# A change to a kernel

A Trainium2 kernel in raw Bass. Each change is traced through the code before it is run; then its result is given, and at the end why.

## The inputs

The reference program's inputs, by name, type and shape:

~~~text
x: float32 [4, 256, 256]
ctx_2048: float32 [4, 256, 256]
mask_Bx1xS2_ff0: float32 [4, 1, 256]
L0_attn_Wq_w: float32 [256, 256]
L0_attn_Wdkv_w: float32 [64, 256]
L0_attn_Wuk_w: float32 [256, 64]
L0_attn_Wuv_w: float32 [256, 64]
L0_attn_Wo_w: float32 [256, 256]
L0_ffn_w_gate_up: float32 [2048, 256]
L0_ffn_w_proj: float32 [256, 1024]
~~~

## The kernel

This version passes the check below. Parts that the changes do not touch are left out, as marked.

~~~python
from contextlib import ExitStack
import numpy as np
import concourse.bass as bass
from concourse import mybir
F32 = mybir.dt.float32
F32R = mybir.dt.float32r
BF16 = mybir.dt.bfloat16
I32 = mybir.dt.int32
U16 = mybir.dt.uint16
ALU = mybir.AluOpType
ACT = mybir.ActivationFunctionType
AX_X = mybir.AxisListType.X
P = 128
B, T, C = 4, 256, 256
HEADS, HS, NL = 16, 16, 64
HID = 1024
QB = T // P
NT = B * QB
CC = C // P
PARTS = 3
Q_PART = (0, 0, 0, 1, 1, 2)
ROWS = HS * len(Q_PART)
MROWS = 2
VW = 32
SCALE = float(HS) ** -0.5
MASK = -3.0e38
LN_EPS = 1e-5
RMS_EPS = float(np.finfo(np.float32).eps)
FP8_MAX = 448.0
FP8_EPS = 1e-12
UP20 = float(2 ** 20)
MAGIC_MIN = 1.5 * 2.0 ** 14
EXPONENT, ONE_AND_HALF = 0x7F800000, 0x00400000
GROUP = 64
WCH = 512
NGU = 2 * HID // P * C // WCH
NWP = C // P * HID // WCH
NW = NGU + NWP
WG = WCH // GROUP
TERN = 257.0 / 512.0
PAIRS = HEADS // 2
NP_ = B * PAIRS
GROUPS = HEADS // 4
PTN = 5
HALF = 512
NJ = HID // P
RING = 3
HR = 3
FILLS = 12
def weight_steps():
    w = []
    for c in range(NW + 2):
        if c < NW:
            w += [("wA", c), ("wB", c), ("wC", c)]
        if 1 <= c <= NW:
            w.append(("wD", c - 1))
        if c >= 2:
            w.append(("wT", c - 2))
    return w
def steps():
    side = weight_steps()
    def some(n):
        taken = side[:n]
        del side[:n]
        return taken
    s = [("xT", 0), ("wqT",), ("wdT",), ("xT", 1), ("keT",), ("ckv", 0), ("proj", "q", 0), ("proj", "k", 0)]
    s += some(2) + [("xT", 2), ("ckv", 1), ("woT",)] + some(2) + [("proj", "q", 1), ("proj", "k", 1)]
    s += some(2) + [("veff",), ("xT", 3), ("ckv", 2), ("V", 0)] + some(2) + [("proj", "q", 2), ("proj", "k", 2)]
    s += some(2)
    fill = {1: [("ckv", 3)], 3: [("proj", "q", 3), ("proj", "k", 3)], 6: [("V", 1)], 8: [("V", 2)], 10: [("V", 3)]}
    for n in range(FILLS):
        s += [("S", 0, n)] + fill.get(n, []) + some(1)
    s += [("Ms", 0), ("M", 0), ("ctxmax",)] + some(4)
    for b in range(B):
        side += [("cq1", b), ("cq2", b), ("cq3", b)]
    fills = (3, 3, 2, 2, 2, 0, 0, 0)
    todo = {}
    def later(gp, *what):
        todo.setdefault(gp, []).extend(what)
    for gp in range(NP_ + 5):
        b, i = divmod(gp, PAIRS)
        s_steps = []
        if gp < NP_:
            s.append(("ST", gp))
            if b + 1 < B:
                n0 = sum(fills[:i])
                s_steps = [("S", b + 1, n) for n in range(n0, n0 + fills[i])]
        s += s_steps[:1] + some(1)
        if gp >= 3 and (gp - 3) % 2 == 0 and (gp - 3) // 2 < NP_ // 2:
            g = (gp - 3) // 2
            s.append(("PV", g))
            last = g == NP_ // 2 - 1
            later(gp + 1, ("YT", g), ("res", g))
            if g % GROUPS == GROUPS - 1:
                n = g // GROUPS
                if n < B - 1:
                    later(gp + 3, ("sta", n), ("rs", n))
                    later(gp + 5, ("nrm", n))
                    later(gp + 6, ("xb", n))
                else:
                    later(gp + 1, ("sta", n), ("rs", n), ("nrm", n), ("xb", n))
        s += s_steps[1:2] + some(0 if b + 1 < B and i < 5 else 2) + s_steps[2:]
        if b + 1 < B and i in (4, 5):
            s.append(("Ms" if i == 4 else "M", b + 1))
        s += todo.pop(gp, [])
    assert not side and not todo
    s.append(("amax",))
    s += [("q2", 0), ("tq", 0), ("q2", 1), ("xa", 0), ("rs2", 0), ("tq", 1), ("n2", 0), ("xa", 1), ("rs2", 1), ("tx", 0), ("n2", 1), ("tx", 1)]
    late = {0: [("q2a", 2), ("q2b", 2)], 1: [("q2c", 2), ("q2a", 3)], 2: [("tq", 2), ("q2b", 3)], 3: [("xa", 2), ("rs2", 2), ("q2c", 3)],
            4: [("n2", 2), ("tq", 3)], 5: [("tx", 2), ("xa", 3), ("rs2", 3)], 6: [("n2", 3)], 7: [("tx", 3)],
            NJ + 1: [("rms", 0)], NJ + 3: [("ln3a", 0)], NJ + 4: [("ln3b", 0), ("ln3a", 1)], NJ + 5: [("ln3b", 1), ("ln3a", 2)],
            NJ + 6: [("ln3b", 2), ("ln3a", 3)], NJ + 7: [("ln3b", 3)]}
    for u in range(2 * NJ + 2):
        if u < 2 * NJ:
            s.append(("gu", u))
        if u >= 2:
            s.append(("pr", u - 2))
        s += late.get(u, [])
    s += [("rms", 1)]
    for n in range(4, 9):
        s += [("ln3a", n)] * (n < 8) + [("ln3b", n - 1)] * (n > 4)
    return s
STEPS = steps()
def plan_banks():
    uses, last, full = {}, [None] * 8, [0] * 8
    ring_a = ring = 0
    for st in STEPS:
        kind = st[0]
        fulls = 2 if kind in ("PV", "ctxmax", "amax") else 1
        if kind in ("xT", "wqT", "wdT", "keT", "ckv", "proj", "woT", "veff", "V"):
            bank, ring_a = ring_a % 6, ring_a + 1
        elif kind in ("ctxmax", "S", "M", "wT", "amax", "tq", "xa", "tx"):
            bank, ring = 6 + ring % 2, ring + 1
        elif kind in ("ST", "gu"):
            bank = 2 * (st[1] % 2)
        elif kind == "PV":
            bank = 4 + st[1] % 2
        elif kind == "rms":
            bank = 0
        else:
            continue
        banks = [bank, bank + 1] if kind in ("ST", "gu") else [bank]
        before = [last[k] for k in banks if last[k]]
        uses[st] = {"bank": bank, "before": sorted(set(before), key=before.index),
                    "full": [full[bank] + n + 1 for n in range(fulls)]}
        for k in banks:
            last[k] = st
        full[bank] += fulls
    for half in range(2):
        banks = [4 + 2 * half, 5 + 2 * half]
        uses[("out", half)] = {"bank": banks[0], "before": [last[k] for k in banks]}
    return uses
USES = plan_banks()
def layer(nc, x, ctx_in, bias, wq, wdkv, wuk, wuv, wo, wgu, wp, out):
    with ExitStack() as stack:
        def sb(name, shape, dt=F32):
            return stack.enter_context(nc.sbuf_tensor(name, shape, dt))
        def sem(name):
            return stack.enter_context(nc.semaphore(name))
        bounce = {t: nc.dram_tensor(f"{t}_bounce", [B, PARTS, CC, P, T], BF16, kind="Internal").ap() for t in "qk"}
        x_tiles = x.rearrange("b (q p) c -> p (b q) c", p=P)
        out_tiles = out.rearrange("b (q p) c -> p (b q) c", p=P)
        with ExitStack() as first:
            def early(name, shape, dt=F32):
                return first.enter_context(nc.sbuf_tensor(name, shape, dt))
            wq_sb = early("wq_sb", [P, CC, C])
            wo_sb = early("wo_sb", [P, CC, C])
            wdkv_sb = early("wdkv_sb", [NL, C])
            wuk_sb = early("wuk_sb", [P, CC, NL])
            wuv_sb = early("wuv_sb", [P, CC, NL])
            wdT = early("wdT", [P, CC, NL])
            wqT = early("wqT", [P, CC, C])
            woT = early("woT", [P, CC, C])
            keT = early("keT", [NL, C])
            veff = early("veff", [NL, C])
            ckvT = early("ckvT", [NL, B * T])
        x1b = sb("x1b", [P, NT, C])
        qctx = sb("qctx", [P, B, CC, C], BF16)
        qxT = sb("qxT", [P, 2, CC, T], BF16)
        yT_sb = sb("yT_sb", [P, 2, T])
        sb("rest_of_early", [P, P])
        with ExitStack() as first:
            stacked = {t: first.enter_context(nc.sbuf_tensor(f"{t}_stacked", [ROWS + MROWS, RING, HEADS, T], BF16)) for t in "qk"}
        x2hi = sb("x2hi", [P, CC, B * T], F32R)
        x2lo = sb("x2lo", [P, CC, B * T], F32R)
        h_hi = sb("h_hi", [P, HR, HALF], F32R)
        h_lo = sb("h_lo", [P, HR, HALF], F32R)
        gate = sb("gate", [P, 2, HALF])
        h = sb("h", [P, 2, HALF])
        h_sq = sb("h_sq", [P, 2, HALF])
        sumsq = sb("sumsq", [P, 2, HALF])
        sb("rest_of_stacked", [P, (2 * HEADS * RING * T * 2 - 4 * (2 * CC * B * T + (2 * HR + 4 * 2) * HALF)) // 4])
        x_sb = sb("x_sb", [P, NT, C])
        ctx_sb = sb("ctx_sb", [P, B, CC, C])
        bias_sb = sb("bias_sb", [P, B, C])
        w_sb = sb("w_sb", [P, NW, WCH], BF16)
        ident = sb("ident", [P, P])
        ident_b = sb("ident_b", [P, P], BF16)
        mask_b = sb("mask_b", [P, P], BF16)
        maskT_b = sb("maskT_b", [P, P], BF16)
        ones = sb("ones", [P, P])
        minus_half = sb("minus_half", [P, NT])
        xT = sb("xT", [P, CC, B * T])
        parts = {t: sb(f"{t}_parts", [P, 2, PARTS, CC, T], BF16) for t in "qk"}
        rest = {t: sb(f"{t}_rest", [P, CC * T]) for t in "qk"}
        v_aug = sb("v_aug", [P, NT, HEADS, VW])
        neg_max = sb("neg_max", [P, B, QB, HEADS])
        neg_parts = sb("neg_parts", [P, B, QB, MROWS, HEADS], BF16)
        negT = sb("negT", [MROWS * HEADS, B, T], BF16)
        probs = sb("probs", [P, PTN, 6 * P])
        ones_b = probs[0:HEADS, 0, 0:RING * T // 2].bitcast(BF16)
        rden = sb("rden", [P, 2, QB, 4])
        y_sb = sb("y_sb", [P, NT, C])
        stats = sb("stats", [P, NT, 6])
# ... lines 215 to 222 left out
        inv = sb("inv", [P, 1])
        scaled = xT[:].rearrange("p c t -> p (c t)").rearrange("p (n v k) -> p n v k", n=2, v=2)
        magic = parts["q"][:].rearrange("p b n c t -> p (b n c t)").bitcast(F32)[:, 0:2 * CC * C].rearrange("p (n k) -> p n k", n=2)
        shifted = parts["k"][:].rearrange("p b n c t -> p (b n c t)").bitcast(F32)[:, 0:2 * CC * C].rearrange("p (n k) -> p n k", n=2)
# ... lines 227 to 241 left out
        psum = stack.enter_context(nc.psum_tensor("psum", [P, 8 * 512], F32))
        def bank(k, n=1):
            return psum[:, 512 * k:512 * (k + n)]
# ... lines 245 to 251 left out
        v_cleared = sem("v_cleared")
        evac = {n: sem(f"{n}_in_sbuf") for n in ("xT", "wqT", "wdT", "keT", "ckv", "woT", "veff", "V")}
        part_hi = sem("part_hi")
        part_lo = sem("part_lo")
# ... lines 256 to 312 left out
        def when_full(eng, st, n=0):
            u = USES[st]
            eng.wait_ge(full[u["bank"]], u["full"][n])
            return u["bank"]
        def last_reader(st):
            kind, n = st[0], st[-1]
            if kind in evac:
                return evac[kind], n + 1 if len(st) > 1 else 1
            return {
                "proj": lambda: (part_lo, 2 * n + 1 + "qk".index(st[1])),
                "ctxmax": lambda: (scale_step, 1),
                "amax": lambda: (scale_step, 6),
                "S": lambda: (max_done, FILLS * st[1] + n + 1),
                "M": lambda: (negT_done, n + 1),
                "ST": lambda: (exp_done, n + 1),
                "PV": lambda: (y_done, n + 1),
                "wT": lambda: (wT_done, n + 1),
                "tq": lambda: (qxT_done, n + 1),
                "xa": lambda: (z2_done, n + 1),
# ... lines 332 to 335 left out
        def take(eng, st):
            for before in USES[st]["before"]:
                eng.wait_ge(*last_reader(before))
            return USES[st]["bank"]
        tok = lambda b: slice(b * T, (b + 1) * T)
        @block.sync
        def _(sp):
# ... lines 343 to 351 left out
            for b in range(B):
# ... lines 353 to 356 left out
                if b >= RING:
                    last = USES[("ST", PAIRS * (b - RING + 1) - 1)]
                    sp.wait_ge(full[last["bank"]], last["full"][0])
                for t in "qk":
                    sp.wait_ge(bounced[t][b], 16)
                    rows = bounce[t][b].rearrange("n c p t -> n (c p t)").rearrange("n (s k) -> n s k", s=HS)
                    for part in range(PARTS):
                        first, n = Q_PART.index(part), Q_PART.count(part)
                        src = rows[0:n] if t == "k" else rows[part:part + 1].to_broadcast([n, HS, HEADS * T])
                        sp.dma_start(stacked[t][HS * first:HS * (first + n), b % RING].rearrange("r h t -> r (h t)"),
                                     src).then_inc(restacked[t][b], 16)
# ... lines 368 to 374 left out
        def _(pool):
            nc.gpsimd.memset(ident[:], 0.0).then_inc(const_raw, 1)
            pool.wait_ge(const_raw, 1)
            nc.gpsimd.affine_select(out=ident[:], in_=ident[:], compare_op=ALU.not_equal, fill=1.0, base=0,
                                    pattern=[[-1, P]], channel_multiplier=1).then_inc(ident_done, 1)
            nc.gpsimd.memset(ones_b, 1.0).then_inc(ones_b_done, 1)
# ... lines 381 to 383 left out
            pool.wait_ge(const_raw, 4)
            nc.gpsimd.affine_select(out=ident_b[:], in_=ident_b[:], compare_op=ALU.not_equal, fill=1.0, base=0,
                                    pattern=[[-1, P]], channel_multiplier=1).then_inc(const_done, 1)
            nc.gpsimd.affine_select(out=mask_b[:], in_=mask_b[:], compare_op=ALU.is_ge, fill=MASK, base=0,
                                    pattern=[[-1, P]], channel_multiplier=1).then_inc(const_done, 1)
            nc.gpsimd.affine_select(out=maskT_b[:], in_=maskT_b[:], compare_op=ALU.is_ge, fill=MASK, base=0,
                                    pattern=[[1, P]], channel_multiplier=-1).then_inc(const_done, 1)
            nc.gpsimd.memset(ones[:], 1.0).then_inc(const_done, 1)
# ... lines 392 to 403 left out
            def rsqrt_of(first, n):
                n_rs[0] += 1
                n_mv[0] += n
                pool.wait_ge(mv_done, n_mv[0])
                cols = slice(first, first + n)
                nc.gpsimd.tensor_scalar(var_eps[:, cols], meanvar[:, cols, 1], LN_EPS, None, ALU.add).then_inc(vare_done, 1)
                pool.wait_ge(vare_done, n_rs[0])
                nc.gpsimd.tensor_tensor(rstd[:, cols], var_eps[:, cols], minus_half[:, cols], ALU.pow).then_inc(rstd_done, 1)
            for st in STEPS:
                kind = st[0]
                if kind == "proj" and st[1] == "k":
                    b = st[2]
                    for n, t in enumerate("qk"):
# ... lines 417 to 429 left out
                elif kind == "res":
                    g = st[1]
                    b, hg = divmod(g, GROUPS)
                    pool.wait_ge(y_done, g + 1)
                    part = (slice(None), slice(2 * b, 2 * b + 2), slice(4 * HS * hg, 4 * HS * (hg + 1)))
# ... lines 435 to 450 left out
                elif kind == "pr":
                    half, j = divmod(st[1], NJ)
                    u = st[1]
                    if j == 0:
# ... lines 455 to 466 left out
        def _(act):
# ... lines 468 to 471 left out
            def copy_out(st, dst, src, done):
                when_full(act, st)
                nc.scalar.activation(dst, src, ACT.Copy).then_inc(done, 1)
            def tail_of_unit(act, u):
                act.wait_ge(h_done, u + 1)
                if u >= HR:
                    act.wait_ge(proj_read, u - HR + 1)
                nc.scalar.activation(h_hi[:, u % HR], h[:, u % 2], ACT.Copy).then_inc(hhi_done, 1)
                if u >= 2:
                    before, j = divmod(u - 2, NJ)
                    if j == NJ - 1:
                        when_full(act, ("rms", before))
                    else:
                        act.wait_ge(sumsq_done, NJ * before + j + 2)
                nc.scalar.activation(h_sq[:, u % 2], h[:, u % 2], ACT.Square).then_inc(hsq_done, 1)
            for st in STEPS:
                kind = st[0]
                k = USES[st]["bank"] if st in USES else None
                if kind == "xT":
                    copy_out(st, xT[:, :, tok(st[1])], bank(k).rearrange("p (c t) -> p c t", c=CC), evac["xT"])
                elif kind == "wqT":
                    copy_out(st, wqT[:].rearrange("p c (s h) -> p c s h", s=HS),
# ... lines 494 to 496 left out
                elif kind == "keT":
                    copy_out(st, keT[:].rearrange("p (s h) -> p s h", s=HS), bank(k)[0:NL, 0:C].rearrange("p (h s) -> p s h", s=HS), evac["keT"])
                elif kind == "veff":
                    copy_out(st, veff[:], bank(k)[0:NL, 0:C], evac["veff"])
                elif kind == "V":
                    b = st[1]
                    act.wait_ge(v_cleared, 1)
                    copy_out(st, v_aug[:, 2 * b:2 * b + 2, :, 0:HS],
                             bank(k).rearrange("p (t h d) -> p t h d", t=QB, d=HS), evac["V"])
                elif kind == "proj" and st[1] == "k":
                    b = st[2]
                    for t in "qk":
                        when_full(act, ("proj", t, b))
                        if b >= 2:
                            act.wait_ge(bounced[t][b - 2], 16)
                        src = bank(USES[("proj", t, b)]["bank"])
                        nc.scalar.activation(parts[t][:, b % 2, 0].rearrange("p c t -> p (c t)"), src, ACT.Copy).then_inc(part_hi, 1)
                    for t in "qk":
# ... lines 515 to 523 left out
                elif kind == "ST":
                    gp = st[1]
                    when_full(act, st)
                    if gp >= PTN:
                        g = (gp - PTN) // 2
                        act.wait_ge(full[USES[("PV", g)]["bank"]], USES[("PV", g)]["full"][0])
                    nc.scalar.activation(probs[:, gp % PTN], bank(k, 2)[:, 0:6 * P], ACT.Exp, scale=SCALE)\
                        .then_inc(exp_done, 1)
                elif kind == "PV":
# ... lines 533 to 536 left out
                    nc.scalar.activation(yT_sb[:, g % 2], bank(k)[:, 0:T], ACT.Copy).then_inc(yT_done, 1)
                elif kind == "wT":
                    c = st[1]
                    when_full(act, st)
                    src = bank(k).bitcast(BF16)[:, 0:WCH]
                    if c < NGU:
                        dst = wguT[:, :, 2 * c * P:2 * (c + 1) * P].rearrange("p c (r n) -> p r c n", r=2)
                        src = src.rearrange("p (r c n) -> p r c n", r=2, c=CC)
                    else:
                        d, j0 = (c - NGU) // 2, 4 * ((c - NGU) % 2)
                        dst = wpT[:, j0:j0 + 4, d * P:(d + 1) * P]
                        src = src.rearrange("p (j n) -> p j n", j=4)
                    nc.scalar.activation(dst, src, ACT.Copy).then_inc(wT_done, 1)
                elif kind == "amax":
                    act.wait_ge(exp_done, NP_)
                    act.wait_ge(const_done, 5)
                    nc.scalar.activation(silu_first[:], ones[:, 0:1], ACT.Silu).then_inc(silu_ready, 1)
                elif kind in ("cq1", "q2", "q2a"):
                    n, b = (st[1], st[1]) if kind == "cq1" else (B + st[1], st[1])
                    which = 0 if kind == "cq1" else 1
                    src = ctx_sb[:, b] if kind == "cq1" else x1[:, 2 * b:2 * b + 2]
                    act.wait_ge(scale_step, 5 * which + 5)
                    if n >= 2:
                        act.wait_ge(shift_done, n - 1)
                    for v in (1, 0):
                        nc.scalar.activation(scaled[:, n % 2, v], src.rearrange("p c n -> p (c n)"), ACT.Copy,
                                             scale=quant[:, which, 2 + v:3 + v]).then_inc(scaled_done, 1)
                elif kind == "tx":
                    b = st[1]
                    when_full(act, st)
                    nc.scalar.activation(x2hi[:, :, tok(b)], bank(k).rearrange("p (c t) -> p c t", c=CC), ACT.Copy).then_inc(x2hi_done, 1)
                elif kind == "gu":
                    u = st[1]
                    when_full(act, st)
                    if u >= 2:
                        act.wait_ge(h_done, u - 1)
                    nc.scalar.activation(gate[:, u % 2], bank(k), ACT.Silu).then_inc(gate_done, 1)
                    if u >= 1:
                        tail_of_unit(act, u - 1)
                    if u == 2 * NJ - 1:
                        tail_of_unit(act, u)
        @block.vector
        def _(dve):
            def copy_out(st, dst, src, done):
                when_full(dve, st)
                nc.vector.tensor_copy(dst, src).then_inc(done, 1)
            def statistics(first, count, z, done, of_done):
                dve.wait_ge(done, of_done)
                for n in range(first, first + count):
                    ins = nc.vector.bn_stats(stats[:, n, :], z[:, n, :])
                    ins.then_inc(stats_done, 1)
                bn["stats"] += count
                dve.wait_ge(stats_done, bn["stats"])
                for n in range(first, first + count):
                    nc.vector.bn_aggr(meanvar[:, n, :], stats[:, n, :]).then_inc(mv_done, 1)
                bn["mv"] += count
            def normalise(first, count, dst, z, done):
                bn["rstd"] += 1
                dve.wait_ge(rstd_done, bn["rstd"])
                for n in range(first, first + count):
                    nc.vector.tensor_scalar(dst[:, n, :], z[:, n, :], meanvar[:, n, 0:1], rstd[:, n:n + 1],
                                            ALU.subtract, ALU.mult).then_inc(done, 1)
            def scales(which, st):
                k = when_full(dve, st, 0)
                nc.vector.tensor_reduce(amax_row[0:1, which:which + 1], bank(k)[0:1, 0:P], AX_X, ALU.max).then_inc(amax_row_done, 1)
                when_full(dve, st, 1)
                q = [quant[:, which, n:n + 1] for n in range(5)]
                n = 5 * which
                nc.vector.tensor_scalar(q[0], bank(k)[:, 256:257], FP8_EPS, None, ALU.max).then_inc(scale_step, 1)
                dve.wait_ge(scale_step, n + 1)
                nc.vector.reciprocal(q[1], q[0]).then_inc(scale_step, 1)
                dve.wait_ge(scale_step, n + 2)
                nc.vector.tensor_scalar(q[2], q[1], FP8_MAX, None, ALU.mult).then_inc(scale_step, 1)
                dve.wait_ge(scale_step, n + 3)
                nc.vector.tensor_scalar(q[3], q[2], UP20, None, ALU.mult).then_inc(scale_step, 1)
                nc.vector.reciprocal(q[4], q[2]).then_inc(scale_step, 1)
                dve.wait_ge(scale_step, n + 5)
            def magic_of(n):
                dve.wait_ge(scaled_done, 2 * n + 1)
                if n >= 2:
                    dve.wait_ge(minus_q_done, n - 1)
                nc.vector.tensor_scalar(magic[:, n % 2].bitcast(I32), scaled[:, n % 2, 1].bitcast(I32), EXPONENT, ONE_AND_HALF,
                                        ALU.bitwise_and, ALU.bitwise_or).then_inc(magic_done, 1)
            def shift_by(n):
                dve.wait_ge(scaled_done, 2 * n + 2)
                dve.wait_ge(magic_done, n + 1)
                nc.vector.scalar_tensor_tensor(out=shifted[:, n % 2], in0=magic[:, n % 2], scalar=MAGIC_MIN, in1=scaled[:, n % 2, 0],
                                               op0=ALU.max, op1=ALU.add).then_inc(shift_done, 1)
            def round_fp8(n):
                dve.wait_ge(shift_done, n + 1)
                if n >= 2:
                    if n - 2 < B:
                        dve.wait_ge(qctx_done, n - 1)
                    else:
                        when_full(dve, ("tq", n - 2 - B))
                nc.vector.scalar_tensor_tensor(out=minus_q[:, n % 2], in0=magic[:, n % 2], scalar=MAGIC_MIN, in1=shifted[:, n % 2],
                                               op0=ALU.max, op1=ALU.subtract).then_inc(minus_q_done, 1)
            def low_part(u):
                dve.wait_ge(hhi_done, u + 1)
                if u >= HR:
                    dve.wait_ge(proj_read, u - HR + 1)
                nc.vector.tensor_tensor(h_lo[:, u % HR], h[:, u % 2], h_hi[:, u % HR].bitcast(F32), ALU.subtract).then_inc(hlo_done, 1)
            grouped = lambda a: a.rearrange("p (g n) -> p g n", n=GROUP)
            spread = lambda a: a.rearrange("p (g o) -> p g o", o=1).to_broadcast([P, WG, GROUP])
            bn = {"stats": 0, "mv": 0, "rstd": 0}
            for st in STEPS:
                kind = st[0]
                k = USES[st]["bank"] if st in USES else None
                if kind == "wdT":
                    copy_out(st, wdT[:].rearrange("p c l -> p (c l)"), bank(k)[:, 0:CC * NL], evac["wdT"])
                elif kind == "ckv":
                    copy_out(st, ckvT[:, tok(st[1])], bank(k)[0:NL, 0:T], evac["ckv"])
                elif kind == "ctxmax":
                    dve.wait_ge(ld["ctx"], 16)
                    nc.vector.tensor_reduce(amax1[:, 0:1], ctx_sb[:].rearrange("p b c n -> p (b c n)"), AX_X, ALU.max,
                                            apply_absolute_value=True).then_inc(amax1_done, 1)
                    scales(0, st)
                elif kind == "proj" and st[1] == "k":
                    b = st[2]
                    for n, t in enumerate("qk"):
                        dve.wait_ge(part_hi, 4 * b + 1 + n)
                        if b >= 1:
                            dve.wait_ge(part_third, 2 * (b - 1) + 1 + n)
                        pst = ("proj", t, b)
                        nc.vector.tensor_tensor(rest[t][:], bank(USES[pst]["bank"]),
                                                          parts[t][:, b % 2, 0].rearrange("p c t -> p (c t)"), ALU.subtract)\
                            .then_inc(part_lo, 1)
                elif kind == "S":
                    b, n = st[1], st[2]
                    qb, h0, nh = (1, 2 * n, 2) if n < 8 else (0, 4 * (n - 8), 4)
                    when_full(dve, st)
                    nc.vector.tensor_reduce(neg_max[:, b, qb, h0:h0 + nh], bank(k).rearrange("p (h t) -> p h t", h=nh),
                                                      AX_X, ALU.max, negate=True).then_inc(max_done, 1)
                elif kind == "Ms":
                    b = st[1]
                    dve.wait_ge(max_done, FILLS * (b + 1))
                    nc.vector.tensor_copy(neg_parts[:, b, :, 0], neg_max[:, b]).then_inc(neg_split, 1)
                    dve.wait_ge(neg_split, 2 * b + 1)
                    nc.vector.tensor_tensor(neg_parts[:, b, :, 1], neg_max[:, b], neg_parts[:, b, :, 0], ALU.subtract).then_inc(neg_split, 1)
                elif kind == "YT":
                    g = st[1]
                    b, hg = divmod(g, GROUPS)
                    pv = ("PV", g)
                    when_full(dve, pv, 1)
                    y = bank(USES[pv]["bank"])[:, T:2 * T].rearrange("p (t h d) -> p t h d", t=QB, d=VW)
                    nc.vector.reciprocal(rden[:, g % 2], y[:, :, :, HS]).then_inc(rden_done, 1)
                    dve.wait_ge(rden_done, g + 1)
                    for t in range(QB):
                        ins = nc.vector.tensor_tensor(
                            y_sb[:, 2 * b + t, 4 * HS * hg:4 * HS * (hg + 1)].rearrange("p (h d) -> p h d", d=HS),
                            y[:, t, :, 0:HS], rden[:, g % 2, t].rearrange("p (h o) -> p h o", o=1).to_broadcast([P, 4, HS]), ALU.mult)
                        if t < QB - 1:
                            ins.then_inc(y_half, 1)
                    ins.then_inc(y_done, 1)
                elif kind == "sta":
                    b = st[1]
                    statistics(2 * b, 2, y_sb, resid_done, GROUPS * (b + 1))
                elif kind == "nrm":
                    b = st[1]
                    normalise(2 * b, 2, x1, y_sb, x1_done)
                    dve.wait_ge(x1_done, 2 * b + 2)
                    nc.vector.tensor_reduce(amax4[:, b:b + 1], x1[:, 2 * b:2 * b + 2, :].rearrange("p t c -> p (t c)"), AX_X, ALU.max,
                                            apply_absolute_value=True).then_inc(amax_done, 1)
                elif kind == "wA":
                    c = st[1]
                    dve.wait_ge(ld[f"wgu{2 * c // NGU}"] if c < NGU else ld["wp"], 16)
                    if c >= 2:
                        dve.wait_ge(wsel_done, 2 * c - 2)
                    nc.vector.tensor_scalar(w_abs[:, c % 2].bitcast(U16), w_sb[:, c].bitcast(U16), 0x7FFF, None,
                                            ALU.bitwise_and).then_inc(wabs_done, 1)
                    dve.wait_ge(wabs_done, c + 1)
                    nc.vector.tensor_reduce(w_sum[:, c % 2], grouped(w_abs[:, c % 2]), AX_X, ALU.add).then_inc(wsum_done, 1)
                    dve.wait_ge(wsum_done, c + 1)
                    nc.vector.tensor_scalar(w_scale[:, c % 2], w_sum[:, c % 2], 1.0 / GROUP, 1e-8, ALU.mult, ALU.max).then_inc(wscale_done, 1)
                elif kind == "wB":
                    c = st[1]
                    dve.wait_ge(wscale_done, c + 1)
                    nc.vector.tensor_scalar(w_thr[:, c % 2], w_scale[:, c % 2], TERN, None, ALU.mult).then_inc(wthr_done, 1)
                    if c >= 2:
                        dve.wait_ge(wdelta_done, c - 1)
                    nc.vector.scalar_tensor_tensor(out=grouped(w_signed[:, c % 2].bitcast(U16)), in0=grouped(w_sb[:, c].bitcast(U16)),
                                                   scalar=0x8000, in1=spread(w_scale[:, c % 2].bitcast(U16)),
                                                   op0=ALU.bitwise_and, op1=ALU.bitwise_or).then_inc(wsel_done, 1)
                elif kind == "wC":
                    c = st[1]
                    dve.wait_ge(wthr_done, c + 1)
                    if c >= 2:
                        dve.wait_ge(wtern_done, c - 1)
                    nc.vector.tensor_tensor(grouped(w_on[:, c % 2]), grouped(w_abs[:, c % 2]), spread(w_thr[:, c % 2]), ALU.is_gt)\
                        .then_inc(wsel_done, 1)
                elif kind == "wD":
                    c = st[1]
                    dve.wait_ge(wback_done, c + 1)
                    dve.wait_ge(wsel_done, 2 * c + 2)
                    nc.vector.tensor_tensor(w_sb[:, c], w_delta[:, c % 2], w_on[:, c % 2], ALU.mult).then_inc(wtern_done, 1)
                elif kind in ("cq1", "q2a"):
                    magic_of(st[1] + B * (kind == "q2a"))
                elif kind in ("cq2", "q2b"):
                    shift_by(st[1] + B * (kind == "q2b"))
                elif kind in ("cq3", "q2c"):
                    round_fp8(st[1] + B * (kind == "q2c"))
                elif kind == "amax":
                    dve.wait_ge(amax_done, B)
                    nc.vector.tensor_reduce(amax1[:, 1:2], amax4[:], AX_X, ALU.max).then_inc(amax1_done, 1)
                    scales(1, st)
                    nc.vector.tensor_tensor(inv[:], quant[:, 0, 4:5], quant[:, 1, 4:5], ALU.mult).then_inc(scale_step, 1)
                elif kind == "q2":
                    magic_of(B + st[1])
                    shift_by(B + st[1])
                    round_fp8(B + st[1])
                elif kind == "tq":
                    b = st[1]
                    when_full(dve, st)
                    if b >= 2:
                        when_full(dve, ("xa", b - 2))
                    nc.vector.tensor_scalar(qxT[:, b % 2].rearrange("p c t -> p (c t)"), bank(k).bitcast(BF16)[:, 0:CC * T],
                                                      FP8_MAX, -FP8_MAX, ALU.min, ALU.max).then_inc(qxT_done, 1)
                elif kind == "xa":
                    b = st[1]
                    when_full(dve, st)
                    dve.wait_ge(scale_step, 11)
                    dve.wait_ge(x1b_done, b + 1)
                    nc.vector.scalar_tensor_tensor(out=z2[:, 2 * b:2 * b + 2, :].rearrange("p t c -> p (t c)"), in0=bank(k),
                                                             scalar=inv[:, 0:1], in1=x1b[:, 2 * b:2 * b + 2, :].rearrange("p t c -> p (t c)"),
                                                             op0=ALU.mult, op1=ALU.add).then_inc(z2_done, 1)
                    statistics(2 * b, 2, z2, z2_done, b + 1)
                elif kind == "n2":
# ... lines 764 to 785 left out
                elif kind == "ln3a":
                    n = st[1]
                    half, i = divmod(n, 4)
                    o = bank(USES[("out", half)]["bank"], 2)
                    if i == 0:
# ... lines 791 to 798 left out
        def _(pe):
            pe.wait_ge(ident_done, 1)
            hi_lo = (x2hi, x2lo)
            def full_up(ins, st, n=0):
                ins.then_inc(full[USES[st]["bank"]], 1)
            for st in STEPS:
                kind = st[0]
                if st in USES:
                    k = take(pe, st)
                if kind == "xT":
                    b = st[1]
                    pe.wait_ge(ld[f"x{b}"], 16)
# ... lines 811 to 815 left out
                elif kind in ("wqT", "woT"):
                    pe.wait_ge(ld[kind[:2]], 16)
                    w = wq_sb if kind == "wqT" else wo_sb
                    for c in range(CC):
                        for o in range(CC):
                            ins = nc.tensor.transpose(bank(k)[:, c * C + o * P:c * C + (o + 1) * P], w[:, o, c * P:(c + 1) * P], ident[:])
                    full_up(ins, st)
                elif kind == "wdT":
# ... lines 824 to 826 left out
                    full_up(ins, st)
                elif kind in ("keT", "veff"):
                    if kind == "keT":
                        pe.wait_ge(ld["wuk"], 16)
                        lhs, rhs = wuk_sb, wq_sb
                    else:
                        pe.wait_ge(ld["wuv"], 16)
                        pe.wait_ge(evac["woT"], 1)
# ... lines 835 to 837 left out
                    full_up(ins, st)
                elif kind == "ckv":
                    b = st[1]
                    pe.wait_ge(evac["xT"], b + 1)
                    pe.wait_ge(evac["wdT"], 1)
                    for c in range(CC):
                        ins = nc.tensor.matmul(bank(k)[0:NL, 0:T], wdT[:, c, :], xT[:, c, tok(b)], start=(c == 0), stop=(c == CC - 1))
                    full_up(ins, st)
                elif kind == "proj":
                    t, b = st[1], st[2]
                    for m in range(CC):
                        o = bank(k)[:, m * T:(m + 1) * T]
                        if t == "q":
                            pe.wait_ge(evac["wqT"], 1)
                            for c in range(CC):
                                ins = nc.tensor.matmul(o, wqT[:, c, m * P:(m + 1) * P], xT[:, c, tok(b)], start=(c == 0), stop=(c == CC - 1))
                        else:
                            pe.wait_ge(evac["keT"], 1)
                            pe.wait_ge(evac["ckv"], b + 1)
                            ins = nc.tensor.matmul(o, keT[:, m * P:(m + 1) * P], ckvT[:, tok(b)], start=True, stop=True)
                    full_up(ins, st)
                elif kind == "V":
                    b = st[1]
                    pe.wait_ge(evac["veff"], 1)
                    pe.wait_ge(evac["ckv"], b + 1)
                    for t in range(QB):
                        ins = nc.tensor.matmul(bank(k)[:, t * C:(t + 1) * C], ckvT[:, b * T + t * P:b * T + (t + 1) * P], veff[:],
                                               start=True, stop=True)
                    full_up(ins, st)
                elif kind in ("ctxmax", "amax"):
                    which = int(kind == "amax")
                    pe.wait_ge(const_done, 5)
# ... lines 870 to 873 left out
                elif kind == "S":
                    b, n = st[1], st[2]
                    qb, h0, nh = (1, 2 * n, 2) if n < 8 else (0, 4 * (n - 8), 4)
                    keys = (qb + 1) * P
                    if n == 0:
# ... lines 879 to 894 left out
                elif kind == "ST":
                    gp = st[1]
                    b, i = divmod(gp, PAIRS)
                    if gp == 0:
                        pe.wait_ge(k_ones, 16 * MROWS)
                    if i == 0:
# ... lines 901 to 905 left out
                    for col, lhs, rhs in ((0, key(a, 0), qry(a, 1, 2)), (1, key(a, 0), qry(a, 0, 1)), (2, key(a, 1), qry(a, 1, 2)),
                                          (3, key(c, 1), qry(c, 1, 2)), (4, key(c, 0), qry(c, 0, 2))):
                        nc.tensor.matmul(s[:, col * P:(6 if col == 4 else col + 1) * P], lhs, rhs, start=(col in (0, 4)), stop=False,
                                         skip_group_check=True)
                    for c0, c1 in ((1, 4), (4, 5)):
# ... lines 911 to 914 left out
                elif kind == "PV":
                    g = st[1]
                    b, hg = divmod(g, GROUPS)
                    if hg == 0:
                        pe.wait_ge(evac["V"], b + 1)
                    pe.wait_ge(exp_done, 2 * g + 2)
                    for kb, qb in ((0, 0), (0, 1), (1, 1)):
                        for i in range(4):
                            pt = probs[:, (2 * g + i // 2) % PTN]
                            col = {0: {(0, 1): 0, (0, 0): 1, (1, 1): 2}, 1: {(1, 1): 3, (0, 0): 4, (0, 1): 5}}[i % 2][(kb, qb)]
                            ins = nc.tensor.matmul(bank(k)[VW * i:VW * (i + 1), qb * P:(qb + 1) * P],
                                                   v_aug[:, 2 * b + kb, 4 * hg + i, :], pt[:, col * P:(col + 1) * P],
                                                   start=(kb == 0 and qb == 0), stop=(kb == qb), skip_group_check=True)
                    full_up(ins, st)
                elif kind == "YT":
# ... lines 930 to 934 left out
                    full_up(ins, ("PV", g))
                elif kind == "wT":
                    c = st[1]
                    pe.wait_ge(const_done, 5)
# ... lines 939 to 967 left out
                elif kind == "gu":
                    half, j = divmod(st[1], NJ)
                    cols = slice(half * HALF, (half + 1) * HALF)
                    if j == 0:
                        pe.wait_ge(wT_done, NW)
                        pe.wait_ge(x2lo_done, 2 * half + 2)
                    for up in range(2):
                        rows = slice(up * HID + j * P, up * HID + (j + 1) * P)
                        for c in range(CC):
                            for n, part in enumerate(hi_lo):
                                ins = nc.tensor.matmul(bank(k + up), wguT[:, c, rows], part[:, c, cols],
                                                       start=(c == 0 and n == 0), stop=(c == CC - 1 and n == 1))
                    full_up(ins, st)
                elif kind == "pr":
                    u = st[1]
                    half, j = divmod(u, NJ)
                    o_use = ("out", half)
                    if j == 0:
# ... lines 986 to 995 left out
                    for i in range(4):
                        for n, part in enumerate((h_hi, h_lo)):
                            ins = nc.tensor.matmul(o[:, C * i:C * (i + 1)], part[:, u % HR, i * P:(i + 1) * P], wpT[:, j, :],
                                                   start=(j == 0 and n == 0 and i % 2 == 0), stop=(j == NJ - 1 and n == 1),
                                                   skip_group_check=True)
                    ins.then_inc(proj_read, 1)
# ... lines 1002 to 1008 left out
_INS = ("x", "ctx_2048", "mask_Bx1xS2_ff0", "L0_attn_Wq_w", "L0_attn_Wdkv_w", "L0_attn_Wuk_w", "L0_attn_Wuv_w",
        "L0_attn_Wo_w", "L0_ffn_w_gate_up", "L0_ffn_w_proj")
def kernel(**inputs):
# ... lines 1012 to 1015 left out
    for name in _INS:
        a = np.ascontiguousarray(inputs[name])
        arrays[f"in_{name}"] = a
        args.append(nc.dram_tensor(f"in_{name}", a.shape, mybir.dt.from_np(a.dtype), kind="ExternalInput").ap())
    args.append(nc.dram_tensor("out_0", (B, T, C), F32, kind="ExternalOutput").ap())
# ... lines 1021 to 1024 left out
~~~

## The check

Each version is built for the chip and then run in the instruction-level simulator with its race detector on. The run must end, and the outputs must be finite and agree with the reference within bounds. A version can fail by a data race, a semaphore race, a deadlock, NaN or inf, wrong values, a read of memory that it has not written, or a refusal by the build. The simulator fills memory that was never written with NaN and refuses most reads of bytes that still belong to an earlier tile.

## Change 1, to the kernel above

~~~diff
--- before.py
+++ after.py
@@ -57,39 +57,47 @@
         if c >= 2:
             w.append(("wT", c - 2))
     return w
+RATE_UP, RATE_UP2 = 16, 24
 def steps():
     side = weight_steps()
     def some(n):
-        taken = side[:n]
-        del side[:n]
+        taken = []
+        while side and (n or side[0][0] == "wT"):
+            taken.append(side.pop(0))
+            n -= taken[-1][0] != "wT"
         return taken
     s = [("xT", 0), ("wqT",), ("wdT",), ("xT", 1), ("keT",), ("ckv", 0), ("proj", "q", 0), ("proj", "k", 0)]
     s += some(2) + [("xT", 2), ("ckv", 1), ("woT",)] + some(2) + [("proj", "q", 1), ("proj", "k", 1)]
-    s += some(2) + [("veff",), ("xT", 3), ("ckv", 2), ("V", 0)] + some(2) + [("proj", "q", 2), ("proj", "k", 2)]
-    s += some(2)
-    fill = {1: [("ckv", 3)], 3: [("proj", "q", 3), ("proj", "k", 3)], 6: [("V", 1)], 8: [("V", 2)], 10: [("V", 3)]}
+    s += some(2) + [("veff",), ("xT", 3), ("ckv", 2), ("V", 0)] + some(2)
+    fill = {0: [("ckv", 3)], 1: [("proj", "q", 2), ("proj", "k", 2)], 3: [("V", 1)], 5: [("proj", "q", 3), ("proj", "k", 3)], 8: [("V", 2)], 10: [("V", 3)]}
     for n in range(FILLS):
-        s += [("S", 0, n)] + fill.get(n, []) + some(1)
-    s += [("Ms", 0), ("M", 0), ("ctxmax",)] + some(4)
+        s += [("S", 0, n)] + fill.get(n, []) + some(n % 2)
+    s += [("Ms", 0), ("M", 0), ("S", 1, 0)] + some(2) + [("S", 1, 1)] + some(2) + [("S", 1, 2)] + some(1)
     for b in range(B):
         side += [("cq1", b), ("cq2", b), ("cq3", b)]
-    fills = (3, 3, 2, 2, 2, 0, 0, 0)
+    fills = {}
+    for b in range(1, B):
+        n = 0
+        for i in range(PAIRS):
+            gp = PAIRS * (b - 1) - 2 + i
+            fills[gp] = [("S", b, n + m) for m in range(1 + i % 2)]
+            n += 1 + i % 2
+        fills[gp] += [("Ms", b)]
     todo = {}
     def later(gp, *what):
         todo.setdefault(gp, []).extend(what)
     for gp in range(NP_ + 5):
-        b, i = divmod(gp, PAIRS)
-        s_steps = []
         if gp < NP_:
             s.append(("ST", gp))
-            if b + 1 < B:
-                n0 = sum(fills[:i])
-                s_steps = [("S", b + 1, n) for n in range(n0, n0 + fills[i])]
-        s += s_steps[:1] + some(1)
+        if gp % PAIRS == 6 and gp < NP_ - PAIRS:
+            s.append(("M", gp // PAIRS + 1))
+        if gp == NP_ - PAIRS:
+            s.append(("ctxmax",))
+        now = fills.get(gp, [])
+        s += now[:1] + some(1)
         if gp >= 3 and (gp - 3) % 2 == 0 and (gp - 3) // 2 < NP_ // 2:
             g = (gp - 3) // 2
             s.append(("PV", g))
-            last = g == NP_ // 2 - 1
             later(gp + 1, ("YT", g), ("res", g))
             if g % GROUPS == GROUPS - 1:
                 n = g // GROUPS
@@ -99,9 +107,7 @@
                     later(gp + 6, ("xb", n))
                 else:
                     later(gp + 1, ("sta", n), ("rs", n), ("nrm", n), ("xb", n))
-        s += s_steps[1:2] + some(0 if b + 1 < B and i < 5 else 2) + s_steps[2:]
-        if b + 1 < B and i in (4, 5):
-            s.append(("Ms" if i == 4 else "M", b + 1))
+        s += now[1:] + some(0 if gp < RATE_UP else 1 if gp < RATE_UP2 else 2)
         s += todo.pop(gp, [])
     assert not side and not todo
     s.append(("amax",))
~~~

### Trace

Step 1. The hunks, in order.
- `RATE_UP, RATE_UP2 = 16, 24`: two constants for pacing side work.
- `some(n)`: pops `n` steps that are not `wT`, and takes every `wT` at the front without counting it. It moves the `w*` and `cq*` steps, so `wT` takes of banks 6 and 7 move.
- Prologue: `proj` 2 moves into the `fill` of `S` 0, with `ckv` 3, `V` 1 and `proj` 3 shifted. It touches ring banks 0-5, `parts`, `rest` and `part_hi`/`part_lo`.
- Fill loop: `some(n % 2)` replaces `some(1)`.
- After `M` 0: `ctxmax` leaves, and `("S", 1, 0..2)` enter with `some(2)`, `some(2)`, `some(1)`. It touches `max_done` and banks 6/7.
- `fills` becomes a dict keyed by gp, with `Ms` attached.
- gp loop: `M` sits at gp % 8 == 6, `ctxmax` at gp == 24, and the second `some` takes 0, 1 or 2. It touches `scale_step` and `scaled_done`.
- `last = ...` and the old `s_steps`/`Ms`/`M` lines are removed.

Step 2. Is any `S` lost or out of order? For b=1, gp = -2+i. fills[-2] holds S(1,0) and fills[-1] holds S(1,1) and S(1,2); the loop never reaches those keys, but the prologue emits exactly these three. Keys 0..5 give S(1,3..11): 1, 2, 1, 2, 1, 2 = 9. `Ms` 1 is at gp 5 and `M` 1 at gp 6. For b=2, keys 6..13 give 12 steps, with `Ms` at 13 and `M` at 14. For b=3, keys 14..21, with `Ms` at 21 and `M` at 22. All `S` steps are ordered by (b, n), so `last_reader`'s `FILLS * st[1] + n + 1` still matches the DVE count on `max_done`. `ST` 8 comes after `M` 1, `ST` 16 after `M` 2 and `ST` 24 after `M` 3. The sequence holds.

Step 3. Does `proj` 2 or 3 break a count? Order by b remains 0, 1, 2, 3, so `part_hi` at `4 * b + 1 + n` and `last_reader`'s `2 * n + 1 + "qk".index(...)` keep their meaning. `ckv` 2 (prologue) precedes `proj` k 2, and `ckv` 3 (fill 0) precedes `proj` 3 (fill 5). V(1) at fill 3 needs `ckv` count 2, and V(3) at fill 10 needs count 4, already issued. Banks are planned from `STEPS` itself, and PE takes them through `USES[st]["before"]`. `proj` 3 on ring banks 0-5 precedes `ST` 0, whose `before` names whoever used its pair last. Closed.

Step 4. Does the moved stacking stall SP? For b = 3, SP waits for the bank count of ST(8*(3-3+1)-1) = ST 7. S(3,0) is at gp 14, after ST 7 in PE order, and `bounced` for b=3 comes from `proj` 3 in the prologue. S(1,0) needs only batch 1, projected before the `S` 0 loop. The SP lines for the `MROWS` rows are left out and are not guessed at; nothing printed blocks here.

Step 5. `ctxmax` moved to gp 24, so who needs its product? ACT in `cq1`: `act.wait_ge(scale_step, 5 * which + 5)`, with which = 0, so scale_step >= 5. Printed increments of `scale_step` are five in DVE's `scales(which, st)`, called from `ctxmax` and `amax`, and one more at the end of `amax`. `scales(0, st)` runs only at DVE's `ctxmax` step. In the earlier order `ctxmax` preceded the whole gp loop. Now the question is whether `cq1` 0 can be taken before gp 24, which needs the count of side items.

Step 6. Size of the side list. NGU = 2*1024//128 = 16, *256 = 4096, //512 = 8. NWP = 256//128 = 2, *1024 = 2048, //512 = 4. NW = 12. `weight_steps` has 36 of `wA`/`wB`/`wC`, 12 `wD` and 12 `wT`, so 48 counted items and 12 free ones. It ends wD 11, wT 10, wT 11. After that come `cq1` 0, `cq2` 0, `cq3` 0 and so on. Item 49 of the counted ones is therefore `cq1` 0.

Step 7. Counted items taken.
- Prologue: two calls of `some(2)` around `xT` 2 give 4; `some(2)` before `veff` gives 6; `some(2)` after V 0 gives 8.
- Fill loop: odd n only, 6 calls, giving 14.
- After `M` 0: 2 + 2 + 1, giving 19.
- gp 0..15: `some(1)` plus `some(0)`, 16 items, giving 35. `some(0)` may still pop a front `wT`, never a `cq`, since `n or side[0][0] == "wT"` is false for it.
- gp 16..21: 1 + 1 each, giving 47.
- gp 22: the first `some(1)` takes item 48, wD 11, then wT 10 and wT 11 free. The second `some(1)` takes item 49, `("cq1", 0)`.
- gp 23: `cq2` 0 and `cq3` 0 (51).
- gp 24: `ST` 24, then `("ctxmax",)`.
- gp 24..26 take 3 each, 51 + 9 = 60 = 48 + 12, so `assert not side and not todo` does not catch anything.

So `cq1` 0 stands in `STEPS` at gp 22, two gp trips ahead of `ctxmax`.

Step 8. Does the early place matter, or could another engine still deliver? Walk each stream.
- ACT is one instruction stream following `STEPS`. At `cq1` 0 it waits for scale_step >= 5. Current value is 0. The increment of `scaled_done` comes after that wait.
- DVE follows `STEPS` too. At `cq1` 0 it calls `magic_of(0)`: `dve.wait_ge(scaled_done, 1)`. `scaled_done` is incremented only by ACT's `cq1`/`q2`/`q2a` activation. DVE's `ctxmax` comes later in the same stream, so `scales(0, st)` is never reached.

ACT waits for DVE's `ctxmax`, and DVE waits for ACT's `cq1`. The cycle needs no timing; both waits sit in program order. PE cannot help: even if its `ctxmax` matmuls ran, the increments belong to DVE. `amax`'s six increments come later still.

Step 9. Might some omitted line raise `scale_step` elsewhere? The thresholds `(scale_step, 1)` for `ctxmax`, `(scale_step, 6)` for `amax`, `n + 5` in `scales`, and 11 at `xa` sum exactly with 5 + 5 + 1 printed increments. No further increment fits.

Step 10. Remaining places: does aliasing fail earlier? `scaled` lies on `xT`, and `magic` and `shifted` on `parts`; their first writes come only at `cq*`, long after `proj` 3, so they do not precede the stall. `wT` bunching: wT 10 and wT 11 take banks 6/7 in turn, each waiting through `last_reader` on `wT_done` or the `S` reader, and ACT evacuates them before `cq1`. The wait `wtern_done`-related lines on PE are left out, but wD 11 precedes wT 10 in the list. `ctxmax` is the sole holder of its bank reader `(scale_step, 1)`, and later ring users come after it. No earlier fault appears.

Step 11. Weighing. One fault is certain on every schedule: `cq1` 0 at gp 22 waits for scales that `ctxmax` at gp 24 produces, and DVE's own `cq1` wait stands before that `ctxmax`. No race or bad value was found ahead of it. The forecast is that the run stops with ACT on `scale_step` and DVE on `scaled_done`, and never ends.

Verdict before the run: it deadlocks (chance of passing: 3 in 100).

### Result

The version deadlocked.

~~~text
DeadlockException: Deadlock detected!
simulate(): machine quiescent with 52 timeline(s) still parked — deadlock:
  core 0 I-120: parked on SemWait { wait: SyncWait { sync_type: semaphore, id: 207, ant_name: Some("y3_done"), wait_mode: sem_ge_imm, wait_value: Some(1), wait_reg: None }, receive_overhead_ns: 0 }
  core 0 I-1217: parked on SemWait { wait: SyncWait { sync_type: semaphore, id: 178, ant_name: Some("scaled_done"), wait_mode: sem_ge_imm, wait_value: Some(1), wait_reg: None }, receive_overhead_ns: 7 }
  core 0 I-2487: parked on SemWait { wait: SyncWait { sync_type: semaphore, id: 175, ant_name: Some("amax1_done"), wait_mode: sem_ge_imm, wait_value: Some(1), wait_reg: None }, receive_overhead_ns: 29 }
[cut]
~~~

## Trying a fix

Steps 7 and 8 found this: I-1217 parks on `scaled_done` >= 1, `cq1` 0's DVE wait, while `amax1_done` >= 1 (I-2487) awaits DVE's later `ctxmax`. The list is cut. `ctxmax` must precede `cq1` 0; heading the `cq` items with it holds at any pacing.

~~~diff
--- before.py
+++ after.py
@@ -74,4 +74,5 @@
         s += [("S", 0, n)] + fill.get(n, []) + some(n % 2)
     s += [("Ms", 0), ("M", 0), ("S", 1, 0)] + some(2) + [("S", 1, 1)] + some(2) + [("S", 1, 2)] + some(1)
+    side += [("ctxmax",)]
     for b in range(B):
         side += [("cq1", b), ("cq2", b), ("cq3", b)]
@@ -92,6 +93,4 @@
         if gp % PAIRS == 6 and gp < NP_ - PAIRS:
             s.append(("M", gp // PAIRS + 1))
-        if gp == NP_ - PAIRS:
-            s.append(("ctxmax",))
         now = fills.get(gp, [])
         s += now[:1] + some(1)
~~~

`ctxmax` becomes counted item 49, at gp 22 behind `S` 3 and `M` 3; `cq1` 0 follows at gp 23. The list grows to 61 items and empties at gp 27, so the assert holds. `plan_banks` recounts banks 6 and 7. By gp 23 every `S` of batch 3 has been reduced, so `magic` overwrites `parts` only after its bounce. The remaining risk is a fault in left-out lines that the deadlock hid. Chance of passing: 88 in 100.

The patched version passed the check.

The run confirms that the cycle is gone and that no second fault shows in the simulator; the patched version was not run on a chip. The patch cures the fault and keeps the pacing rates. It gives up the place at gp 24, and every `cq` step comes one counted place later. A fixed place at gp 22, before the `some` calls, would also put `ctxmax` ahead of `cq1` 0; that version was not run. That `magic` overwrites `parts` only after the bounce rests on left-out `S` waits.

## Why change 1 failed

The rule comes from the code: in one engine's stream, a wait cannot stand before the step that brings about its own cause. The passing kernel emitted `ctxmax` before the gp loop and appended the `cq` steps after it. A chip would hang too (not run); the Trainium skill's page on debugging hangs lists unsatisfiable semaphore waits as a cause.

The trace in hindsight. The forecast of the deadlock was right, for the right cause. Steps 7 and 8 decided it, and the recount gives the same places and the same 60 items. The scalar engine's wait on `scale_step` is not among the printed lines of the message and is read from the code. The patched version, which moves `ctxmax` ahead of `cq1` 0 and shifts the `cq` steps by one counted place, passed.

Step 4 is false in "comes from `proj` 3 in the prologue": `fill` puts `proj` 3 at key 5, inside the `S` 0 loop, as step 3 itself had it. The conclusion stands, since that loop still precedes gp 0.

Two smaller statements are also off, without effect on the verdict. Step 7 lets `some(0)` pop a front `wT`, but the `some(1)` before it in the same trip has already drained every `wT` at the front. Step 10 names only `wT_done` or the `S` reader for `wT` 10 and 11: `M` 3 is the ring use just before `wT` 10, so `wT` 11 takes its bank and waits on `negT_done`, and `M` 3 stands ahead of `cq1` 0.

Step 4 left the SP lines for the `MROWS` rows open and step 10 the left-out PE waits. The first result shows that the vector stream reached the `cq1` wait, so neither stopped it earlier, and the pass shows that neither blocks later. Step 8 treated the PE only as a hypothetical; the message adds a wait for `amax1_done`, whose printed increments also stand behind `magic_of(0)`.

To carry over. When a change paces steps from a side list by count but places their producer at a fixed trip, count the items taken up to that trip and compare the order of producer and consumer in each engine's stream.
